# A change to a kernel

A Trainium2 kernel in raw Bass for eight cores. Each change is traced through the code before it is run; then its result is given, and at the end why.

## The inputs

From the reference program:

~~~python
kernel_name = 'mk_hybrid_d1_jaxref_r8_1bf10c'
~~~

The reference program's inputs, by name, type and shape, before any split over the cores:

~~~text
L0_attn_a_x: float32 [4, 1024, 128]
L0_attn_a_W_kv: float32 [128, 32]
L0_attn_a_g_kv: float32 [32]
L0_attn_a_W_kdec: float32 [32, 128]
L0_attn_a_W_vdec: float32 [32, 128]
L0_attn_a_W_q: float32 [128, 64]
L0_attn_a_W_qdec: float32 [64, 128]
L0_attn_a_W_krope: float32 [128, 512]
L0_attn_a_W_qrope: float32 [64, 512]
L0_attn_a_W_o: float32 [128, 128]
L0_attn_b_time_decay: float32 [128]
L0_attn_b_time_first: float32 [128]
L0_attn_b_time_mix: float32 [128]
L0_attn_b_Wk: float32 [128, 128]
L0_attn_b_Wv: float32 [128, 128]
L0_attn_b_Wr: float32 [128, 128]
L0_attn_b_Wo: float32 [128, 128]
L0_ffn_W1: float32 [512, 128]
L0_ffn_b1: float32 [512]
L0_ffn_W2: float32 [128, 512]
L0_ffn_b2: float32 [128]
~~~

## The kernel

This version passes the check below. Parts that the changes do not touch are left out, as marked.

~~~python
import numpy as np
from concourse import mybir
from contextlib import ExitStack
F32 = mybir.dt.float32
F32R = mybir.dt.float32r
BF16 = mybir.dt.bfloat16
ALU = mybir.AluOpType
ACT = mybir.ActivationFunctionType
AX = mybir.AxisListType
NCORES, NBATCH = 8, 4
PER_BATCH = NCORES // NBATCH
P = 128
T, C = 1024, 128
NB = T // P
H = T // 2
HB = H // P
Q = 256
QB = Q // P
NCHUNK = T // Q
NHEAD, HD, ROPE = 16, 8, 32
QR, KVR = 64, 32
G, HG = 4, 4
GW = HG * HD
SCALE = float(1.0 / np.sqrt(np.float32(HD + ROPE)))
RMS_EPS, LN_EPS = 1e-6, 1e-5
NEVER = -3.0e38
HIDDEN = -1.0e30
# ... lines 28 to 33 stand in the diff
VROW = NHEAD * VS + VW - VS + 1
# ... lines 35 to 41 stand in the diff
GROUPS = list(range(G - 1, -1, -1))
STAGES = [(c, g) for c in range(NCHUNK) for g in GROUPS]
NSTAGE = len(STAGES)
STEPS = [(s, j, p) for s, (c, g) in enumerate(STAGES) for j in range(QB * (c + 1)) for p in range(HG // 2)]
NSTEP = len(STEPS)
FIRST_STEP = [STEPS.index((s, 0, 0)) for s in range(NSTAGE)] + [NSTEP]
PIECES = [(s, h, i, k) for s, (c, g) in enumerate(STAGES) for h in range(HG)
          for i in range(QB * c, QB * (c + 1)) for k in range(i // HB + 1)]
NPIECE = len(PIECES)
PIECE_END = [max(n for n, x in enumerate(PIECES) if x[0] == s) + 1 for s in range(NSTAGE)]
# ... lines 52 to 58 stand in the diff
    for name, w in widths.items():
        at[name] = slice(start, start + w)
# ... lines 61 to 69 stand in the diff
JOBS = dict(
    ln=dict(ln=0, ln_apply=3), turn=dict(turn=0, turned=1),
    qT=dict(qT=0, qT_copy=1), kv=dict(kv=0, kv_mean=1), kvT=dict(kv_scale=0, kvT=1, kvT_copy=2),
    content=dict(content=0, content_high=1, content_low=2), v=dict(v=0, v_copy=1), out=dict(out=0, normalise=2),
    heads=dict(heads=0, heads_copy=1), project=dict(project=0, project_add=2),
# ... lines 75 to 90 left out
def rows(u):
    return [("raw", u), ("swapped", u)]
def products(u):
    return [("raw_mul", u), ("swapped_mul", u)]
def make_order():
    at = {n: [] for n in range(NSTEP)}
    def put(n, *tasks):
        for task in tasks:
            for job, behind in jobs_of(task):
                at[min(n + behind, NSTEP - 1)].append(job)
    order = []
    done, turned, split = 0, -1, -1
    def pieces_to(n):
        nonlocal done, turned, split
        while done < min(n, NPIECE):
            order.append(("piece", done))
            done += 1
# ... lines 108 to 142 stand in the diff
        put(end + 3, ("out", s))
        if s % G == G - 1:
# ... lines 145 to 150 stand in the diff
        for tasks, long in ((ffn(u, 1), FFN_STEPS), (rwkv(u), RWKV_STEPS)):
            for task, behind in tasks:
                put(n + behind, task)
# ... lines 154 to 168 stand in the diff
    order += [("gelu_table",)] + straight(ffn(2, 1)[:2]) + [("mlp", 2, 1), ("ffn_out", 2, 1), ("mlp", 1, 2), ("ffn_add", 2, 1)]
    order += straight(rwkv(2)[:4]) + [("rr", 2), ("tanh", 2), ("ffn_out", 1, 2), *straight(rwkv(2)[4:5]), ("ratio", 2), ("ffn_add", 1, 2),
# ... lines 171 to 173 left out
    for job in order:
# ... lines 175 to 179 left out
        else:
# ... lines 181 to 187 stand in the diff
    where, had, before = {}, [0] * NSHARED, None
    holds, open_ = [None] * NSHARED, range(NSHARED)
    last_use = [-1] * NSHARED
    order, emitted = [], set()
    def emit(job):
        nonlocal open_, before
        if job in emitted:
            return
        if job[0] in READ_BY:
# ... lines 197 to 207 left out
            where[job] = (bank, had[bank])
# ... lines 209 to 215 stand in the diff
        order.append(job)
        emitted.add(job)
    for job in jobs:
# ... lines 219 to 225 left out
def ln_rows(name):
    if name.startswith("pro"):
        k = int(name[-1])
# ... lines 229 to 235 stand in the diff
        def sem(name):
            return ctx.enter_context(nc.semaphore(name))
        def under(*buffers):
            with ExitStack() as place:
                return [place.enter_context(nc.sbuf_tensor(name, shape, F32))[:] for name, *shape in buffers]
        hid, xf_even, xf_odd, kmin, ek, kv, w12_sb, above, below, w_own, w_former, wk0, wk, er, mixed = under(
            ("hid", P, NF, H), ("xf_even", P, H), ("xf_odd", P, Q), ("kmin", P, H), ("ek", P, H), ("kv", P, H), ("w12_sb", P, 2, FF),
            ("above", P, FF), ("below", P, FF), ("w_own", P, 3 * C), ("w_former", P, 3 * C),
            ("wk0", P, Q), ("wk", P, Q), ("er", P, Q), ("mixed", P, Q))
        xf = [xf_even, xf_odd]
        w1, w2 = w12_sb[:, 0, :], w12_sb[:, 1, :]
        q_stack = [sb("q0", [P, NHEAD, H], F32R), sb("q1", [P, NHEAD, H], F32R)]
        k_stack = [sb(f"k{i}", [P, NHEAD, H], F32R) for i in range(2)]
# ... lines 249 to 254 stand in the diff
        flag = consts[:, CONST_AT["flag"]]
        ident_b = sb("ident_b", [P, P], BF16)
        future_rows = sb("future_rows", [P, P], BF16)
        future_strip = sb("future_strip", [P, H])
# ... lines 259 to 263 left out
        w_qrope = w_early[Q0:P, EARLY_AT["w_qrope"]]
# ... lines 265 to 268 left out
        xn = sb("xn", [P, HB, C])
        stats = sb("stats", [P, HB, 6])
        mv = sb("mv", [P, HB, 2])
# ... lines 272 to 288 stand in the diff
        m_high = sb("m_high", [2 * HG * QB, P], F32R)
        m_parts = [sb(f"m_parts{i}", [2 * HG * QB, P], F32R) for i in range(2)]
# ... lines 291 to 303 left out
        b1_col = w_late[:, LATE_AT["b1"]]
# ... lines 305 to 312 stand in the diff
        b_ps = [bank(f"b_ps{i}") for i in range(B_RING)]
        acc = bank("acc")
# ... lines 315 to 323 stand in the diff
        pool_set = sem("pool_set")
        full_ = [sem(f"full{i}") for i in range(NSHARED)]
        read_ = [sem(f"read{i}") for i in range(NSHARED)]
        ln_step = sem("ln_step")
        rstd_ready = sem("rstd_ready")
# ... lines 329 to 335 stand in the diff
        col_step, mix_ready, abs_ready = sem("col_step"), sem("mix_ready"), sem("abs_ready")
        scale_step, tern_step = sem("scale_step"), sem("tern_step")
        edge_moved, exp_done = sem("edge_moved"), sem("exp_done")
        state_set, scanned = sem("state_set"), sem("scanned")
        wk0_ready, wk_ready, num_ready, sig_ready = sem("wk0_ready"), sem("wk_ready"), sem("num_ready"), sem("sig_ready")
        rec_ready, gated, mixed_ready = sem("rec_ready"), sem("gated"), sem("mixed_ready")
        stored = sem("stored")
        def full(eng, *use):
            b, n = WHERE[use]
            eng.wait_ge(full_[b], n)
            return shared[b]
        def read(eng, *use):
            b, n = WHERE[use]
            eng.wait_ge(read_[b], n)
# ... lines 350 to 356 stand in the diff
                eng.wait_ge(x_in[int(kind[-1])], 16)
# ... lines 358 to 361 left out
            elif kind.startswith("rwkv"):
                read(eng, "ffn_out", int(u), 1)
# ... lines 364 to 370 stand in the diff
            def take(*use):
                b, n = WHERE[use]
                if n == BEFORE[b] + 1 and b >= PAIRS:
                    pe.wait_ge(probs_ready, NSTEP)
                elif n == BEFORE[b] + 1 and b >= SHARED:
                    pe.wait_ge(max_done, NPIECE)
                elif n > 1:
                    pe.wait_ge(read_[b], n - 1)
                return shared[b]
            def give(ins, *use):
                ins.then_inc(full_[WHERE[use][0]], 1)
# ... lines 382 to 391 left out
                give(nc.tensor.matmul(ps[Q0:P, :], w_q, xT[k], start=True, stop=True), "qT", k)
# ... lines 393 to 410 left out
                give(nc.tensor.matmul(ps[:, :], w, qkvT[k][rows, :], start=True, stop=True), "content", k, x_)
            def values_of(k):
                read(pe, "kvT", k)
                ps = take("v", k)
                for i in range(HB):
                    ins = nc.tensor.matmul(ps[:, i * P:(i + 1) * P], qkvT[k][0:KVR, i * P:(i + 1) * P], w_vdec,
                                           start=True, stop=True)
                give(ins, "v", k)
# ... lines 419 to 440 stand in the diff
                    pe.wait_ge(read_[SHARED + n], BEFORE[SHARED + n])
# ... lines 442 to 449 left out
                give(nc.tensor.transpose(ps[0:2 * HG * QB, 0:P], joined[:, s % 2, :], ident), "maximum", s)
            def step(n):
                s, j, p = STEPS[n]
                c, g = STAGES[s]
                if n == FIRST_STEP[s]:
                    pe.wait_ge(m_in[s % 2], 16 * QB * (s // 2 + 1))
                if n >= B_RING:
                    pe.wait_ge(probs_ready, n - B_RING + 1)
                elif BEFORE[PAIRS + n] > 0:
                    pe.wait_ge(read_[PAIRS + n], BEFORE[PAIRS + n])
                ps = b_ps[n % B_RING]
                diagonal = j - QB * c
                for hh in range(2):
                    h = HG * g + 2 * p + hh
                    ins = nc.tensor.matmul(ps[:, hh * Q:(hh + 1) * Q], k_stack[j // HB][0:NROW, h, j % HB * P:(j % HB + 1) * P],
                                           q_stack[c * Q // H][0:NROW, h, c * Q % H:c * Q % H + Q], start=(hh == 0 or diagonal < 0), stop=diagonal < 0)
                if diagonal >= 0:
                    blocks = ps[:, :].rearrange("p (h q) -> p h q", h=2)[:, :, diagonal * P:(diagonal + 1) * P]
                    ins = nc.tensor.matmul(blocks, ident_b[:], future_rows[:].unsqueeze(1).broadcast_to([P, 2, P]),
                                           start=False, stop=True)
                ins.then_inc(b_full, 1)
# ... lines 471 to 547 left out
            for kind, *at in ORDER:
# ... lines 549 to 560 left out
                elif kind == "v":
# ... lines 562 to 567 stand in the diff
                    piece(*at)
# ... lines 569 to 591 left out
        def _(act):
            def turn(name):
                n = ln_rows(name).stop - ln_rows(name).start
# ... lines 595 to 600 stand in the diff
                    if n >= 2:
                        full(act, "hidden", *FFNS[n - 2], NF - 1)
                    freed(nc.scalar.activation(xf[n % 2][:, 0:W], ps[:, 0:W], ACT.Copy), "turn", name)
                else:
# ... lines 605 to 608 left out
                    else:
                        last = xw[u - 1][:, widths[u - 1]:widths[u - 1] + 1]
                        read(act, "turn", f"rwkv_{u - 1}")
                        nc.scalar.activation(xw[u][:, 0:1], last, ACT.Copy,
                                             scale=flag if u == 1 else 1.0).then_inc(edge_moved, 1)
# ... lines 614 to 616 left out
            def take_kv(k):
                ps = full(act, "kvT", k)
# ... lines 619 to 626 stand in the diff
                    act.wait_ge(pool_set, 4)
                ps = full(act, "v", k)
                dst = v_all[:, k * HB:(k + 1) * HB, 0:NHEAD * VS].rearrange("p i (h d) -> p i h d", d=VS)[:, :, :, 0:HD]
                src = ps[:, :].rearrange("p (i h d) -> p i h d", i=HB, d=HD)
                for i in range(HB):
# ... lines 632 to 649 stand in the diff
                src, dst = b_ps[n % B_RING], probs[:, n % P_RING, :]
                if j == QB * c + 1:
                    src = src[:, :].rearrange("p (h q) -> p h q", h=2)[:, :, P:Q]
                    dst = dst.rearrange("p (h q) -> p h q", h=2)[:, :, P:Q]
                else:
                    src = src[:, :]
                nc.scalar.activation(dst, src, ACT.Exp, scale=SCALE).then_inc(probs_ready, 1)
# ... lines 657 to 691 left out
            def rates():
                act.wait_ge(late_in, 16)
                nc.scalar.activation(rate[:], w_late[:, LATE_AT["decay"]], ACT.Exp).then_inc(col_step, 1)
                act.wait_ge(col_step, 1)
# ... lines 696 to 703 stand in the diff
            for kind, *at in ORDER:
# ... lines 705 to 712 left out
                elif kind == "v_copy":
# ... lines 714 to 720 stand in the diff
                elif kind == "acc":
# ... lines 722 to 733 left out
        def _(dve):
# ... lines 735 to 748 left out
            def apply(name):
# ... lines 750 to 758 left out
                ins.then_inc(ln_step, 1)
            def latent_kv(k):
                ps = full(dve, "kv", k)
                if k > 0:
# ... lines 763 to 771 stand in the diff
                dve.wait_ge(kv_power, k + 1)
# ... lines 773 to 802 stand in the diff
                width = min(P * (i + 1), H * (kh + 1)) - kh * H
# ... lines 804 to 884 left out
            def ratio(u):
                W = widths[u]
                dve.wait_ge(scanned, 2 * u + 2)
                nc.vector.scalar_tensor_tensor(num, kv[:, 0:W], first_w[:, 0:1], skv[u][:, 0:W], ALU.mult, ALU.add).then_inc(num_ready, 1)
# ... lines 889 to 891 left out
                dve.wait_ge(gated, u)
# ... lines 893 to 909 stand in the diff
                    scale_kv(*at)
# ... lines 911 to 914 left out
                elif kind == "swapped_mul":
# ... lines 916 to 923 stand in the diff
                    join(*at)
# ... lines 925 to 948 left out
        def _(pool):
# ... lines 950 to 954 left out
            def kv_root(half):
# ... lines 956 to 965 stand in the diff
                nc.gpsimd.tensor_scalar(unmix[:], mix_col, -1.0, 1.0, ALU.mult, ALU.add).then_inc(mix_ready, 1)
                pool.wait_ge(mix_ready, 1)
                w = w_late[:, LATE_AT["wk"].start:LATE_AT["wr"].stop]
                nc.gpsimd.tensor_scalar(w_own, w, mix_col, None, ALU.mult).then_inc(mix_ready, 1)
                nc.gpsimd.tensor_scalar(w_former, w, unmix[:, 0:1], None, ALU.mult).then_inc(mix_ready, 1)
# ... lines 971 to 974 left out
                    def step(k, ins):
                        ins.then_inc(tern_step, 1)
                        pool.wait_ge(tern_step, 5 * m + k)
# ... lines 978 to 989 left out
            def gate(u):
                read(pool, "rr", u)
                nc.gpsimd.tensor_scalar(er, er, 0.5, 0.5, ALU.mult, ALU.add).then_inc(sig_ready, 1)
                pool.wait_ge(sig_ready, u)
                pool.wait_ge(num_ready, u)
                nc.gpsimd.tensor_tensor(num, num, er, ALU.mult).then_inc(gated, 1)
            def flag_rows():
                for half in range(2):
# ... lines 998 to 1003 stand in the diff
            nc.gpsimd.memset(v_all[:], 1.0).then_inc(pool_set, 1)
            pool.wait_ge(pool_set, 3)
            for kind, *at in ORDER:
# ... lines 1007 to 1010 left out
                elif kind == "kv_mean":
# ... lines 1012 to 1017 stand in the diff
                    ternary()
                elif kind == "scan" and at[0] > 0:
                    weight_sum(*at)
                elif kind == "ratio":
# ... lines 1022 to 1042 stand in the diff
                for i in range(QB):
                    at = c * Q % H + i * P
# ... lines 1045 to 1050 stand in the diff
            def store(u):
                start, n = UNITS[u]
                read(sp, "ffn_out", u, 2)
# ... lines 1054 to 1067 stand in the diff
                    store(*at)
            sp.wait_ge(stored, 16 * 2)
def rope_tables(first):
    inv_freq = 1.0 / 10000.0 ** (np.arange(0, ROPE, 2, dtype=np.float32) / ROPE)
    freqs = np.outer(np.arange(T, dtype=np.float32), inv_freq)
    emb = np.concatenate([freqs, freqs], -1).astype(np.float32)
# ... lines 1074 to 1084 stand in the diff
    less = np.full((2, NHEAD, H), -1.0)
    return np.stack([hide, less, less]).astype(np.float32), np.stack([suffix, prefix])[None].astype(np.float32)
def at_rows(a, start):
    blank = lambda n: np.zeros((n, a.shape[1]), a.dtype)
    return np.concatenate([blank(start), a, blank(P - start - a.shape[0])], 0)
def by_number(w, d, heads):
    return w.reshape(w.shape[0], -1, heads, d).transpose(0, 1, 3, 2).reshape(w.shape)
# ... lines 1092 to 1094 left out
def kernel(L0_attn_a_x, L0_attn_a_W_kv, L0_attn_a_g_kv, L0_attn_a_W_kdec, L0_attn_a_W_vdec, L0_attn_a_W_q, L0_attn_a_W_qdec,
# ... lines 1096 to 1098 left out
    import concourse.bacc as bacc
    from concourse.bass_utils import run_bass_kernel_spmd
# ... lines 1101 to 1107 stand in the diff
                            host(L0_attn_a_W_o)], 1)
    late = np.concatenate([host(w).T for w in (L0_attn_b_Wk, L0_attn_b_Wv, L0_attn_b_Wr, L0_attn_b_Wo)]
# ... lines 1110 to 1114 left out
    same = {"early": np.ascontiguousarray(early), "late": np.ascontiguousarray(late),
            "w12": np.ascontiguousarray(np.stack([w1, w2], 1))}
    in_maps = []
    for core in range(NCORES):
        b, half = divmod(core, PER_BATCH)
        first = half == 0
# ... lines 1121 to 1129 stand in the diff
    r = run_bass_kernel_spmd(nc, in_maps, core_ids=list(range(NCORES)))
    y = np.empty((NBATCH, T, C), np.float32)
    for core in range(NCORES):
        b, half = divmod(core, PER_BATCH)
        y[b, half * H:(half + 1) * H] = r.results[core]["out"].transpose(1, 0, 2).reshape(H, C)
    return y
~~~

## The check

Each version is built for the chip and then run in the instruction-level simulator with its race detector on. The run must end, and the outputs must be finite and agree with the reference within bounds. A version can fail by a data race, a semaphore race, a deadlock, NaN or inf, wrong values, a read of memory that it has not written, or a refusal by the build. The simulator fills memory that was never written with NaN and refuses most reads of bytes that still belong to an earlier tile.

## Change 1, to the kernel above

~~~diff
--- before.py
+++ after.py
@@ -28,6 +28,8 @@
 Q_LOW, K_HIGH, Q_HIGH, K_LOW = range(4)
 HIGH, LOW = (Q_HIGH, K_HIGH), (Q_LOW, K_LOW)
 NTERM = 3 * (HD + ROPE)
+PICK_AT = (2, 0), (1, 3)
+N_PICK = (4 * HG + 2) * ROPE
 FLAG_ROW, M_ROW, NROW = NTERM, NTERM + 1, NTERM + 3
 VS = HD + 1
 VW = 32
@@ -35,7 +37,9 @@
 FF = 4 * C
 NF = FF // P
 K_CLAMP, K_EPS = 60.0, 1e-16
-SHARED, A_RING, B_RING, P_RING, T_RING = 3, 2, 2, 6, 3
+SHARED, A_RING, B_RING, P_RING = 3, 2, 2, 6
+NUNIT, MOVED = 4 * G, 2 * G
+ACT_HEADS = 3
 PAIRS = SHARED + A_RING
 NSHARED = PAIRS + B_RING
 Q0 = P - QR
@@ -52,7 +56,7 @@
 UNITS = [(0, HB), (HB, QB), (HB + QB, QB)]
 RW = P + P // 2
 EARLY = dict(w_kv=KVR, w_q=QR, w_dec=P, w_vdec=P, w_qrope=G * RW, w_krope=G * RW, w_o=C)
-CONST = dict(ident=P, future=P, future_t=P, low_mask=1, flag=1, g=1)
+CONST = dict(ident=P, future_t=P, low_mask=1, flag=1, g=1)
 LATE = dict(wk=C, wv=C, wr=C, wo=C, b1=NF, decay=1, first=1, mix=1, b2=C)
 def columns(widths):
     at, start = {}, 0
@@ -61,9 +65,10 @@
         start += w
     return at, start
 EARLY_AT, N_EARLY = columns(EARLY)
+N_FIRST = EARLY_AT["w_qrope"].start
 CONST_AT, N_CONST = columns(CONST)
 LATE_AT, N_LATE = columns(LATE)
-NPLACE = 6
+NTERMS = 3
 LEAD = 12
 TURN_BEHIND = 2
 SPLIT_BEHIND = 2
@@ -108,35 +113,40 @@
             if done in PIECE_END:
                 order.append(("join", PIECE_END.index(done)))
             if done >= PIECE_END[turned + 1] + TURN_BEHIND or done == NPIECE:
-                turned += 1
-                order.append(("maximum", turned))
+                settle("maximum")
             if split < turned and (done >= PIECE_END[split + 1] + TURN_BEHIND + SPLIT_BEHIND or done == NPIECE):
-                split += 1
-                order.append(("split", split))
+                settle("split")
+    def settle(kind):
+        nonlocal turned, split
+        if kind == "maximum" and turned + 1 < NSTAGE and done >= PIECE_END[turned + 1]:
+            turned += 1
+            order.append(("maximum", turned))
+        elif kind == "split" and split < turned:
+            split += 1
+            order.append(("split", split))
+    def tick(t, *early):
+        out = rows(t) if t < NUNIT and t not in early else []
+        if t > 0:
+            out += [("high", t - 1), ("low", t - 1)]
+        if t < NUNIT:
+            out += products(t)
+        for u in early:
+            out += rows(u) if u > t else []
+        if 0 < t <= MOVED:
+            for h in range(HG):
+                out += [("restack", t - 1, h), ("stacked", t - 1, h)]
+        elif t > MOVED:
+            out.append(("fill", t - 1))
+        return out
     order += straight([(("ln", "pro0"), 0)]) + [
-        ("flag_rows",), ("turn", "pro0"), ("turned", "pro0"), ("qT", 0), ("kv", 0), ("qT_copy", 0), ("kv_mean", 0),
-        *rows(0), *rows(1), *products(0), ("kv_scale", 0), ("kvT", 0), *products(1), ("high", 0), ("low", 0), ("kvT_copy", 0),
-        *rows(2), ("content", 0, 0), ("content", 0, 1), ("content_high", 0, 0), ("high", 1), ("low", 1), ("fill", 0),
-        ("content_high", 0, 1), *products(2), ("content_low", 0, 0), ("content_low", 0, 1), *rows(3),
-        *rows(4), ("masks",), ("v", 0), ("v_copy", 0), ("ln", "pro1")]
-    between = {3: [("ln_apply", "pro1")], 4: [("turn", "pro1"), ("turned", "pro1")], 5: [("qT", 1), ("kv", 1), ("qT_copy", 1), ("kv_mean", 1)],
-               7: [("kv_scale", 1), ("kvT", 1), ("kvT_copy", 1)], 8: [("content", 1, 0), ("content_high", 1, 0)],
-               9: [("content_low", 1, 0), ("content", 1, 1), ("content_high", 1, 1)], 10: [("content_low", 1, 1), ("v", 1), ("v_copy", 1)],
-               11: [("content_fill", 1)]}
-    for u in range(3, 16):
-        order += products(u) + [("high", u - 1), ("low", u - 2)]
-        if u % 2:
-            order.append(("fill", u // 2 - 1))
-        if u == 4:
-            order.append(("content_fill", 0))
-        order += between.get(u, [])
-        if u == 12:
-            order.append(("maxima",))
-        if u + 2 < 16:
-            order += rows(u + 2)
-        if u >= 13:
-            pieces_to(4 * (u - 12))
-    order += [("high", 15), ("low", 14), ("low", 15), ("fill", 7), ("setup",)]
+        ("flag_rows",), ("turn", "pro0"), ("turned", "pro0"), ("kv", 0), ("kv_mean", 0), ("qT", 0), ("qT_copy", 0),
+        *rows(0), ("raw_mul", 0), ("kv_scale", 0), ("kvT", 0), ("swapped_mul", 0), ("kvT_copy", 0), *rows(1),
+        ("content", 0, 1), ("content", 0, 0), ("content_high", 0, 1), ("content_high", 0, 0), ("content_low", 0, 1),
+        ("content_low", 0, 0), ("content_fill",), *tick(1, 1, 2), ("maxima",), *tick(2, 2, 3), ("v", 0), ("v_copy", 0)]
+    pieces_to(PIECE_END[0] // 2)
+    order += tick(3, 3)
+    pieces_to(PIECE_END[0])
+    order.append(("pairs",))
     for s, (c, g) in enumerate(STAGES[:-1]):
         end = FIRST_STEP[s + 1]
         put(end + 2, ("acc", s))
@@ -145,6 +155,8 @@
             put(end + 6, ("heads", c))
             put(end + 8, ("project", c))
     n = FIRST_STEP[8] + 2
+    put(n - 12, ("late_load",))
+    put(n - 2, ("rates",))
     put(n, ("ternary_load",), ("mix_weights",))
     put(n + 6, ("ternary",))
     for u, n in ((0, FIRST_STEP[8] + 24), (1, FIRST_STEP[12] + 12)):
@@ -154,15 +166,44 @@
             n += long
     for task, behind in ffn(1, 2)[:2]:
         put(n - 1 + behind, task)
-    for n, (s, j, p) in enumerate(STEPS):
+    half_one = {
+        2: ([("ln", "pro1")], []),
+        3: ([("ln_apply", "pro1")], [("turn", "pro1"), ("turned", "pro1"), ("kv", 1), ("kv_mean", 1), ("qT", 1), ("qT_copy", 1)]),
+        4: ([("kv_scale", 1), ("kvT", 1), ("kvT_copy", 1)],
+            [("content", 1, 1), ("content_high", 1, 1), ("content_low", 1, 1), ("content", 1, 0), ("content_high", 1, 0), ("content_low", 1, 0)]),
+        5: ([("v", 1), ("v_copy", 1)], [])}
+    for t in range(2 * (G + 2), NUNIT + 1):
+        at[FIRST_STEP[G] + 1 + 5 * (t - 2 * (G + 2))] += tick(t)
+    def step(n):
+        order.extend(at[n])
+        order.append(("step", n))
+        if n % 2 == 1 and n > 1:
+            order.append(("values", (n - 3) // 2))
+    for k in range(2, G + 2):
+        s = k - 2
+        begin, end = half_one[k]
+        settle("maximum")
+        order += tick(2 * k)
+        settle("split")
+        order += begin
+        pieces_to(PIECE_END[s] + HG)
+        order += tick(2 * k + 1)
+        if k == 2:
+            order.append(("setup",))
+        for n in range(FIRST_STEP[s], FIRST_STEP[s + 1]):
+            step(n)
+            pieces_to(min(PIECE_END[s] + HG + 2 * (n - FIRST_STEP[s] + 1), PIECE_END[s + 1]))
+        order += end
+    settle("maximum")
+    pieces_to(PIECE_END[G] + HG)
+    settle("split")
+    for n in range(FIRST_STEP[G], NSTEP):
+        s = STEPS[n][0]
         steps = FIRST_STEP[s + 1] - FIRST_STEP[s]
         local = n - FIRST_STEP[s]
         more = PIECE_END[s + 1] - PIECE_END[s] if s + 1 < NSTAGE else 0
-        pieces_to(PIECE_END[s] + LEAD + more * local // steps)
-        order += at[n]
-        order.append(("step", n))
-        if n % 2 == 1 and n > 1:
-            order.append(("values", (n - 3) // 2))
+        pieces_to(min(PIECE_END[s] + LEAD + more * local // steps, done + 3 if s == G else NPIECE))
+        step(n)
     last = NSTAGE - 1
     order += [("values", NSTEP // 2 - 1), ("steps_done",)]
     order += straight([((kind, at_), 0) for kind, at_ in (("acc", last), ("out", last), ("heads", NCHUNK - 1), ("project", NCHUNK - 1))])
@@ -181,7 +222,7 @@
             spread.append(job)
     return spread
 READ_BY = dict(
-    raw="raw_mul", swapped="swapped_mul", turn="turned", qT="qT_copy", kv="kv_mean", kvT="kvT_copy", content="content_low",
+    raw="raw_mul", swapped="swapped_mul", restack="stacked", turn="turned", qT="qT_copy", kv="kv_mean", kvT="kvT_copy", content="content_low",
     v="v_copy", maximum="split", out="normalise", heads="heads_copy", project="project_add", abs_sum="scales", hidden="gelu",
     ffn_out="ffn_add", rk="clamp", rv="kv_mul", rr="tanh", rwkv_out="rwkv_add")
 def place(jobs):
@@ -209,7 +250,7 @@
             holds[bank], last_use[bank] = job, len(order)
         elif job[0] == "maxima":
             open_, before = [*range(SHARED), *range(PAIRS, NSHARED)], list(had)
-        elif job[0] == "setup":
+        elif job[0] == "pairs":
             open_, before[PAIRS:] = range(SHARED), had[PAIRS:]
         elif job[0] == "steps_done":
             open_ = range(NSHARED)
@@ -229,7 +270,7 @@
         return slice(k * HB, (k + 1) * HB)
     start, n = UNITS[int(name[-1])]
     return slice(start, start + n)
-def build_program(nc, x, rope_table, k_rows, q_row, const, early, late, w12, out):
+def build_program(nc, x, rope_table, k_rows, q_row, const, future, head_picks, early, late, w12, out):
     with ExitStack() as ctx:
         def sb(name, shape, dt=F32):
             return ctx.enter_context(nc.sbuf_tensor(name, shape, dt))
@@ -249,6 +290,8 @@
         table = sb("table", [P, 2, T])
         consts = sb("consts", [P, N_CONST])
         w_early = sb("w_early", [P, N_EARLY])
+        with nc.sbuf_tensor("pick", [P, N_PICK], F32R) as place:
+            pick = place[:]
         w_late = sb("w_late", [P, N_LATE])
         ident = consts[:, CONST_AT["ident"]]
         low_mask = consts[0:2 * HG * QB, CONST_AT["low_mask"]]
@@ -272,17 +315,17 @@
         var_eps = sb("var_eps", [P, HB])
         rstd = sb("rstd", [P, HB])
         half_neg = sb("half_neg", [P, HB])
-        oT, heads, headsT = under(("oT", P, Q), ("heads", P, QB, C), ("headsT", P, Q))
-        prefix_xT = sb("prefix_xT", [P, H])
+        oT, heads, headsT = (sb(n, [P, Q])[:] for n in ("oT", "heads", "headsT"))
+        heads = heads.rearrange("p (i c) -> p i c", i=QB)
         qkvT = [sb(f"qkvT{k}", [P, H])[:] for k in range(2)]
         probs = sb("probs", [P, P_RING, 2 * Q])
         kvn = sb("kvn", [P, HB, KVR])
-        kv_square = sb("kv_square", [P, HB, KVR])
+        kv_square = xn[:, :, 0:KVR]
         kv_sum, kv_mean, kv_rms = (sb(n, [P, HB]) for n in ("kv_sum", "kv_mean", "kv_rms"))
         cont = sb("cont", [P, 4, H], F32R)
-        rope = [sb(f"rope{i}", [P, 4, H], F32R) for i in range(2)]
-        turned_by, swapped = probs[:, 0:T_RING, :], probs[:, T_RING:T_RING + 2, :]
-        xT = [prefix_xT[:], probs[:, T_RING + 2, :]]
+        (rope_f,) = under(("rope_f", P, 8, H))
+        rope = sb("rope", [P, 8, H], F32R)
+        xT = [rope_f[:, 6, :], qkvT[0]]
         v_all = sb("v_all", [P, NB, VROW])
         mx = sb("mx", [P, 2, HG * QB])
         joined = sb("joined", [P, 2, 2 * HG * QB])
@@ -305,8 +348,8 @@
         b2_row = w_late[0:1, LATE_AT["b2"]]
         mix_col = w_late[:, LATE_AT["mix"]]
         w_out = w_late[:, LATE_AT["wo"]]
-        rate, decay, first_w, unmix, eps_col, table_col = (
-            sb(n, [P, 1]) for n in ("rate", "decay", "first_w", "unmix", "eps_col", "table_col"))
+        small = sb("small", [P, 6])
+        rate, decay, first_w, unmix, eps_col, table_col = (small[:, n:n + 1] for n in range(6))
         def bank(name):
             return ctx.enter_context(nc.psum_tensor(name, [P, H], F32))
         a_ps = [bank(f"a_ps{i}") for i in range(A_RING)]
@@ -315,9 +358,10 @@
         shared = [bank(f"shared{i}") for i in range(SHARED)] + a_ps + b_ps
         x_in = [sem(f"x{k}_in") for k in range(2)]
         const_in, early_in, late_in, w12_in = sem("const_in"), sem("early_in"), sem("late_in"), sem("w12_in")
-        table_in, rows_in = sem("table_in"), sem("rows_in")
-        cont_in = [sem(f"cont{k}_in") for k in range(2)]
-        fill_in = [sem(f"fill{f}_in") for f in range(2 * G)]
+        table_in, rows_in = [sem(f"table{k}_in") for k in range(2)], sem("rows_in")
+        early_rope_in, mask_in, picks_in = sem("early_rope_in"), sem("mask_in"), sem("picks_in")
+        cont_in = [sem(f"cont{g}_in") for g in range(G)]
+        fill_in = {u: sem(f"fill{u}_in") for u in range(MOVED, NUNIT)}
         m_in = [sem(f"m{i}_in") for i in range(2)]
         masks_ready = sem("masks_ready")
         set_up = sem("set_up")
@@ -329,7 +373,7 @@
         kv_step, kv_power = sem("kv_step"), sem("kv_power")
         cont_rounded = sem("cont_rounded")
         rope_added, rope_rounded = sem("rope_added"), sem("rope_rounded")
-        rope_low = [sem(f"rope_low{i}") for i in range(T_RING)]
+        rope_low = sem("rope_low")
         a_full, max_done, max_joined, max_rounded = sem("a_full"), sem("max_done"), sem("max_joined"), sem("max_rounded")
         b_full, probs_ready, pv_done = sem("b_full"), sem("probs_ready"), sem("pv_done")
         acc_out, rsum_ready = sem("acc_out"), sem("rsum_ready")
@@ -350,7 +394,28 @@
         def freed(ins, *use):
             ins.then_inc(read_[WHERE[use][0]], 1)
         def rope_unit(u):
-            return u // (2 * G), GROUPS[u // 2 % G], u % 2
+            return u // (2 * G), GROUPS[u // 2 % G], 1 - u % 2
+        def rope_slot(u):
+            return u % 3 if u < MOVED else u % 4
+        def rope_parts(u):
+            slot = rope_slot(u)
+            return rope[:, 2 * slot, :], rope[:, 2 * slot + 1, :]
+        def rope_plain(u):
+            slot = rope_slot(u)
+            return rope_f[:, 2 * slot, :], rope_f[:, 2 * slot + 1, :]
+        def content_rows(half, g, x_):
+            stack = (q_stack if x_ == 0 else k_stack)[half]
+            for n, part in enumerate((Q_HIGH, Q_HIGH, Q_LOW) if x_ == 0 else (K_HIGH, K_LOW, K_HIGH)):
+                start = NTERMS * ROPE + HD * n
+                yield (stack[start:start + HD, HG * g:HG * (g + 1), :].bitcast(F32),
+                       cont[HG * HD * g:HG * HD * (g + 1), part, :].bitcast(F32))
+        def slot_free(eng, u):
+            if 3 <= u < MOVED:
+                full(eng, "restack", u - 3, HG - 1)
+            elif MOVED <= u < MOVED + 3:
+                full(eng, "restack", (6, 7, 5)[u - MOVED], HG - 1)
+            elif u >= MOVED + 4:
+                eng.wait_ge(fill_in[u - 4], 16 * 2 * NTERMS)
         def x_ready(eng, name):
             kind, _, u = name.partition("_")
             if kind.startswith("pro"):
@@ -364,7 +429,7 @@
             else:
                 read(eng, "rwkv_out", int(u))
         def low_made(eng, u):
-            eng.wait_ge(rope_low[u % T_RING], u // T_RING + 1)
+            eng.wait_ge(rope_low, u + 1)
         block = ctx.enter_context(nc.Block())
         @block.tensor
         def _(pe):
@@ -419,22 +484,38 @@
             def rope_rows(kind, u):
                 k, g, x_ = rope_unit(u)
                 read(pe, "qT" if x_ == 0 else "turn", k if x_ == 0 else f"pro{k}")
+                if u == 0 and kind == "raw":
+                    pe.wait_ge(early_rope_in, 16)
                 w, src = (w_qrope, qkvT[k][Q0:P, :]) if x_ == 0 else (w_krope, xT[k])
                 ps = take(kind, u)
                 start = g * RW + (P // 2 if kind == "swapped" else 0)
                 give(nc.tensor.matmul(ps[:, :], w[:, start:start + P], src, start=True, stop=True), kind, u)
+            def restack(u, h):
+                k, g, x_ = rope_unit(u)
+                if u == 0 and h == 0:
+                    pe.wait_ge(picks_in, 16)
+                if h == 0:
+                    low_made(pe, u)
+                ps = take("restack", u, h)
+                high, low = rope_parts(u)
+                for n, part in enumerate((high, low)):
+                    start = (4 * h + PICK_AT[x_][n]) * ROPE
+                    ins = nc.tensor.matmul(ps[0:3 * ROPE, :], pick[:, start:start + 3 * ROPE], part, start=n == 0, stop=n == 1)
+                give(ins, "restack", u, h)
             def piece(n):
                 s, h, i, kh = PIECES[n]
                 c, g = STAGES[s]
                 if n == 0:
                     pe.wait_ge(rows_in, 16 * 4)
-                    pe.wait_ge(cont_in[0], 16 * NPLACE)
                 if n == 0 or PIECES[n - 1][0] != s:
                     if c == 0:
-                        pe.wait_ge(fill_in[s], 16 * NPLACE)
+                        pe.wait_ge(cont_in[g], 16 * 2 * NTERMS)
                     elif c == NCHUNK // 2:
-                        pe.wait_ge(fill_in[s - G], 16 * NPLACE)
-                        pe.wait_ge(cont_in[1], 16 * NPLACE)
+                        for u in (MOVED + 2 * (s - 2 * G), MOVED + 2 * (s - 2 * G) + 1):
+                            pe.wait_ge(fill_in[u], 16 * 2 * NTERMS)
+                if c == 0 and i == 0:
+                    for u in (2 * s, 2 * s + 1):
+                        read(pe, "restack", u, h)
                 if n >= A_RING:
                     pe.wait_ge(max_done, n - A_RING + 1)
                 elif BEFORE[SHARED + n] > 0:
@@ -562,6 +643,8 @@
                     values_of(*at)
                 elif kind in ("raw", "swapped"):
                     rope_rows(kind, *at)
+                elif kind == "restack":
+                    restack(*at)
                 elif kind == "setup":
                     pe.wait_ge(masks_ready, 2)
                 elif kind == "piece":
@@ -595,6 +678,8 @@
                 W = n * P
                 ps = full(act, "turn", name)
                 if name.startswith("pro"):
+                    if name == "pro1":
+                        full(act, "swapped", MOVED - 1)
                     freed(nc.scalar.activation(xT[int(name[-1])], ps[:, :], ACT.Copy), "turn", name)
                 elif name.startswith("ffn"):
                     n = FFNS.index((int(name[-1]), int(name[3])))
@@ -619,8 +704,9 @@
                 freed(nc.scalar.activation(qkvT[k][0:KVR, :], ps[0:KVR, :], ACT.Copy, scale=g_col), "kvT", k)
             def content_high(k, x_):
                 ps = full(act, "content", k, x_)
-                if k == 1 and x_ == 0:
-                    act.wait_ge(cont_in[0], 16 * NPLACE)
+                if k == 1 and x_ == 1:
+                    for g in range(G):
+                        act.wait_ge(cont_in[g], 16 * 2 * NTERMS)
                 nc.scalar.activation(cont[:, HIGH[x_], :], ps[:, :], ACT.Copy).then_inc(cont_rounded, 1)
             def set_v(k):
                 if k == 0:
@@ -632,18 +718,17 @@
                     ins = nc.scalar.activation(dst[:, i], src[:, i], ACT.Copy)
                 freed(ins, "v", k)
             def rope_high(u):
+                high, low = rope_parts(u)[0], rope_plain(u)[1]
+                act.wait_ge(rope_added, u + 1)
+                nc.scalar.activation(high, low, ACT.Copy).then_inc(rope_rounded, 1)
+            def stacked(u, h):
                 k, g, x_ = rope_unit(u)
-                f = u // 2
-                act.wait_ge(rope_added, u + 1)
-                if f >= 2:
-                    act.wait_ge(fill_in[f - 2], 16 * NPLACE)
-                nc.scalar.activation(rope[f % 2][:, HIGH[x_], :], turned_by[:, u % T_RING, :], ACT.Copy).then_inc(rope_rounded, 1)
+                ps = full(act, "restack", u, h)
+                dst = (q_stack if x_ == 0 else k_stack)[k][0:3 * ROPE, HG * g + h, :]
+                freed(nc.scalar.activation(dst, ps[0:3 * ROPE, :], ACT.Copy), "restack", u, h)
             def step(n):
                 s, j, p = STEPS[n]
                 c, g = STAGES[s]
-                if n == 0:
-                    for u in range(4 * G - T_RING, 4 * G):
-                        low_made(act, u)
                 act.wait_ge(b_full, n + 1)
                 if n >= P_RING:
                     act.wait_ge(pv_done, (n - P_RING) // 2 + 1)
@@ -696,8 +781,9 @@
                 nc.scalar.activation(decay[:], rate[:], ACT.Exp, scale=-1.0).then_inc(col_step, 1)
                 nc.scalar.activation(first_w[:], w_late[:, LATE_AT["first"]], ACT.Exp).then_inc(col_step, 1)
             act.dma_start(consts[:], const).then_inc(const_in, 16)
-            act.dma_start(w_early[:], early).then_inc(early_in, 16)
-            act.dma_start(w_late[:], late).then_inc(late_in, 16)
+            act.dma_start(w_early[:, 0:N_FIRST], early[:, 0:N_FIRST]).then_inc(early_in, 16)
+            act.dma_start(w_early[:, N_FIRST:N_EARLY], early[:, N_FIRST:N_EARLY]).then_inc(early_rope_in, 16)
+            act.dma_start(future_strip[:, H - P:H], future).then_inc(mask_in, 16)
             act.wait_ge(const_in, 16)
             nc.scalar.activation(ident_b[:], ident, ACT.Copy).then_inc(masks_ready, 1)
             nc.scalar.activation(future_rows[:], consts[:, CONST_AT["future_t"]], ACT.Copy).then_inc(masks_ready, 1)
@@ -714,7 +800,9 @@
                     set_v(*at)
                 elif kind == "high":
                     rope_high(*at)
-                elif kind == "setup":
+                elif kind == "stacked" and at[1] < ACT_HEADS:
+                    stacked(*at)
+                elif kind == "rates":
                     rates()
                 elif kind == "step":
                     step(*at)
@@ -763,9 +851,9 @@
                     full(dve, "kvT", k - 1)
                 freed(nc.vector.tensor_copy(kvn[:].rearrange("p i r -> p (i r)"), ps[:, 0:HB * KVR]), "kv", k)
                 read(dve, "kv", k)
-                nc.vector.tensor_tensor(kv_square[:], kvn[:], kvn[:], ALU.mult).then_inc(kv_step, 1)
+                nc.vector.tensor_tensor(kv_square, kvn[:], kvn[:], ALU.mult).then_inc(kv_step, 1)
                 dve.wait_ge(kv_step, 4 * k + 1)
-                nc.vector.tensor_reduce(kv_sum[:], kv_square[:], AX.X, ALU.add).then_inc(kv_step, 1)
+                nc.vector.tensor_reduce(kv_sum[:], kv_square, AX.X, ALU.add).then_inc(kv_step, 1)
                 dve.wait_ge(kv_step, 4 * k + 2)
                 nc.vector.tensor_scalar(kv_mean[:], kv_sum[:], 1.0 / KVR, RMS_EPS, ALU.mult, ALU.add).then_inc(kv_step, 1)
             def scale_kv(k):
@@ -773,30 +861,32 @@
                 nc.vector.tensor_tensor(kvn[:], kvn[:], kv_rms[:].unsqueeze(2).broadcast_to([P, HB, KVR]),
                                         ALU.mult).then_inc(kv_step, 1)
             def content_low(k, x_):
-                dve.wait_ge(cont_rounded, 2 * k + x_ + 1)
+                dve.wait_ge(cont_rounded, 2 * k + 2 - x_)
                 ps = full(dve, "content", k, x_)
                 freed(nc.vector.tensor_tensor(cont[:, LOW[x_], :], ps[:, :], cont[:, HIGH[x_], :].bitcast(F32),
                                               ALU.subtract), "content", k, x_)
             def raw_product(u):
                 cols = slice(u // (2 * G) * H, (u // (2 * G) + 1) * H)
-                if u == 0:
-                    dve.wait_ge(table_in, 16)
+                if u % MOVED == 0:
+                    dve.wait_ge(table_in[u // MOVED], 16)
                 ps = full(dve, "raw", u)
-                if u >= T_RING:
-                    low_made(dve, u - T_RING)
-                freed(nc.vector.tensor_tensor(turned_by[:, u % T_RING, :], ps[:, :], table[:, 0, cols], ALU.mult), "raw", u)
+                slot_free(dve, u)
+                high, low = rope_plain(u)
+                freed(nc.vector.tensor_tensor(low, ps[:, :], table[:, 0, cols], ALU.mult), "raw", u)
             def swapped_product(u):
                 cols = slice(u // (2 * G) * H, (u // (2 * G) + 1) * H)
                 ps = full(dve, "swapped", u)
-                if u > 1:
-                    dve.wait_ge(rope_added, u - 1)
-                freed(nc.vector.tensor_tensor(swapped[:, u % 2, :], ps[:, :], table[:, 1, cols], ALU.mult), "swapped", u)
+                high, low = rope_plain(u)
+                freed(nc.vector.tensor_tensor(high, ps[:, :], table[:, 1, cols], ALU.mult), "swapped", u)
             def rope_rest(u):
+                high, low = rope_parts(u)
+                dve.wait_ge(rope_rounded, u + 1)
+                nc.vector.tensor_tensor(low, rope_plain(u)[1], high.bitcast(F32), ALU.subtract).then_inc(rope_low, 1)
+            def stacked(u, h):
                 k, g, x_ = rope_unit(u)
-                parts = rope[u // 2 % 2]
-                dve.wait_ge(rope_rounded, u + 1)
-                nc.vector.tensor_tensor(parts[:, LOW[x_], :], turned_by[:, u % T_RING, :], parts[:, HIGH[x_], :].bitcast(F32),
-                                        ALU.subtract).then_inc(rope_low[u % T_RING], 1)
+                ps = full(dve, "restack", u, h)
+                dst = (q_stack if x_ == 0 else k_stack)[k][0:3 * ROPE, HG * g + h, :]
+                freed(nc.vector.tensor_copy(dst, ps[0:3 * ROPE, :]), "restack", u, h)
             def piece(n):
                 s, h, i, kh = PIECES[n]
                 c, g = STAGES[s]
@@ -893,17 +983,12 @@
                 if u > 1:
                     full(dve, "rwkv_out", u - 1)
                 nc.vector.tensor_tensor(mixed, num, wk, ALU.mult).then_inc(mixed_ready, 1)
-            def masks():
-                dve.wait_ge(const_in, 16)
-                nc.vector.tensor_copy(future_strip[:, H - P:H], consts[:, CONST_AT["future"]]).then_inc(set_up, 1)
             nc.vector.memset(future_strip[:, 0:H - P], 0.0).then_inc(set_up, 1)
             for kind, *at in ORDER:
                 if kind == "ln":
                     layer_norm(*at)
                 elif kind == "ln_apply":
                     apply(*at)
-                elif kind == "masks":
-                    masks()
                 elif kind == "kv_mean":
                     latent_kv(*at)
                 elif kind == "kv_scale":
@@ -916,8 +1001,11 @@
                     swapped_product(*at)
                 elif kind == "low":
                     rope_rest(*at)
+                elif kind == "stacked" and at[1] >= ACT_HEADS:
+                    stacked(*at)
                 elif kind == "maxima":
-                    dve.wait_ge(set_up, 2)
+                    dve.wait_ge(set_up, 1)
+                    dve.wait_ge(mask_in, 16)
                 elif kind == "piece":
                     piece(*at)
                 elif kind == "join":
@@ -956,10 +1044,23 @@
                 pool.wait_ge(kv_step, 4 * half + 3)
                 nc.gpsimd.tensor_tensor(kv_rms[:], kv_mean[:], half_neg[:], ALU.pow).then_inc(kv_power, 1)
             def rope_sum(u):
-                t = turned_by[:, u % T_RING, :]
+                high, low = rope_plain(u)
                 read(pool, "raw", u)
                 read(pool, "swapped", u)
-                nc.gpsimd.tensor_tensor(t, t, swapped[:, u % 2, :], ALU.add).then_inc(rope_added, 1)
+                nc.gpsimd.tensor_tensor(low, low, high, ALU.add).then_inc(rope_added, 1)
+            def fill(u):
+                half, g, x_ = rope_unit(u)
+                low_made(pool, u)
+                high, low = rope_parts(u)
+                dst = (q_stack if x_ == 0 else k_stack)[half]
+                for n, part in enumerate((high, high, low) if x_ == 0 else (low, high, high)):
+                    rows = dst[ROPE * n:ROPE * (n + 1), HG * g:HG * (g + 1), :]
+                    pool.dma_start(rows.bitcast(F32), part.bitcast(F32)).then_inc(fill_in[u], 16)
+                if u == MOVED:
+                    for x in range(2):
+                        read(pool, "content", half, x)
+                for rows, part in content_rows(half, g, x_):
+                    pool.dma_start(rows, part).then_inc(fill_in[u], 16)
             def mix_weights():
                 pool.wait_ge(b_full, FIRST_STEP[G * NCHUNK // 2])
                 pool.wait_ge(late_in, 16)
@@ -998,6 +1099,7 @@
                     pool.dma_start(k_stack[half][FLAG_ROW:NROW, :, :], k_rows[:, half].bitcast(F32R)).then_inc(rows_in, 16)
                     row = q_stack[half][FLAG_ROW:FLAG_ROW + 1, :, :]
                     pool.dma_start(row, q_row[:, half].bitcast(F32R)).then_inc(rows_in, 16)
+            pool.dma_start(pick, head_picks.bitcast(F32R)).then_inc(picks_in, 16)
             nc.gpsimd.memset(ones[:], 1.0).then_inc(pool_set, 1)
             nc.gpsimd.memset(half_neg[:], -0.5).then_inc(pool_set, 1)
             nc.gpsimd.memset(eps_col[:], K_EPS).then_inc(pool_set, 1)
@@ -1012,6 +1114,8 @@
                     kv_root(*at)
                 elif kind == "swapped_mul":
                     rope_sum(*at)
+                elif kind == "fill":
+                    fill(*at)
                 elif kind == "mix_weights":
                     mix_weights()
                 elif kind == "scales":
@@ -1022,21 +1126,13 @@
                     gate(*at)
         @block.sync
         def _(sp):
-            def stack(half, heads_, parts, start, d, landed):
-                for n, (a, b) in enumerate(((Q_HIGH, K_HIGH), (Q_HIGH, K_LOW), (Q_LOW, K_HIGH))):
-                    rows = slice(start + d * n, start + d * (n + 1))
-                    sp.dma_start(q_stack[half][rows, heads_, :].bitcast(F32), parts[:, a, :].bitcast(F32)).then_inc(landed, 16)
-                    sp.dma_start(k_stack[half][rows, heads_, :].bitcast(F32), parts[:, b, :].bitcast(F32)).then_inc(landed, 16)
-            def fill(f):
-                half, g = f // G, GROUPS[f % G]
-                low_made(sp, 2 * f)
-                low_made(sp, 2 * f + 1)
-                heads_ = slice(HG * g, HG * (g + 1))
-                stack(half, heads_, rope[f % 2][:], 0, ROPE, fill_in[f])
-            def content_fill(half):
+            def content_fill():
                 for x_ in range(2):
-                    read(sp, "content", half, x_)
-                stack(half, slice(0, NHEAD), cont[:], 3 * ROPE, HD, cont_in[half])
+                    read(sp, "content", 0, x_)
+                for g in GROUPS:
+                    for x_ in range(2):
+                        for rows, part in content_rows(0, g, x_):
+                            sp.dma_start(rows, part).then_inc(cont_in[g], 16)
             def maximum(s):
                 c, g = STAGES[s]
                 read(sp, "maximum", s)
@@ -1045,6 +1141,9 @@
                     dst = q_stack[c * Q // H][M_ROW:M_ROW + 2, HG * g:HG * (g + 1), at:at + P]
                     src = m_parts[s % 2][i * 2 * HG:(i + 1) * 2 * HG, :]
                     sp.dma_start(dst.bitcast(F32), src.bitcast(F32)).then_inc(m_in[s % 2], 16)
+            def late_load():
+                full(sp, "restack", MOVED - 1, HG - 1)
+                sp.dma_start(w_late[:], late).then_inc(late_in, 16)
             def ternary_load():
                 sp.wait_ge(b_full, FIRST_STEP[G * NCHUNK // 2])
                 sp.dma_start(w12_sb, w12).then_inc(w12_in, 16)
@@ -1054,14 +1153,15 @@
                 sp.dma_start(out[:, start - HB:start - HB + n, :], xs[:, start:start + n, :]).then_inc(stored, 16)
             for k in range(2):
                 sp.dma_start(xs[:, k * HB:(k + 1) * HB, :], x[:, k * HB:(k + 1) * HB, :]).then_inc(x_in[k], 16)
-            sp.dma_start(table[:], rope_table).then_inc(table_in, 16)
+                cols = slice(k * H, (k + 1) * H)
+                sp.dma_start(table[:, :, cols], rope_table[:, :, cols]).then_inc(table_in[k], 16)
             for kind, *at in ORDER:
-                if kind == "fill":
-                    fill(*at)
-                elif kind == "content_fill":
+                if kind == "content_fill":
                     content_fill(*at)
                 elif kind == "split":
                     maximum(*at)
+                elif kind == "late_load":
+                    late_load()
                 elif kind == "ternary_load":
                     ternary_load()
                 elif kind == "store":
@@ -1074,11 +1174,16 @@
     sign = np.where(np.arange(ROPE) < ROPE // 2, -1.0, 1.0).astype(np.float32)[:, None]
     whole = np.stack([np.repeat(np.cos(emb).T, HG, 0), np.repeat(np.sin(emb).T * sign, HG, 0)], 1).astype(np.float32)
     return whole if not first else np.concatenate([whole[:, :, 0:H], whole[:, :, 0:H]], 2)
+def future_mask():
+    return np.where(np.arange(P)[None, :] > np.arange(P)[:, None], NEVER, 0.0).astype(np.float32)
+def head_picks():
+    one = by_number(np.eye(P), HG, ROPE).reshape(P, HG, 1, ROPE)
+    zero = np.zeros((P, HG, 2, ROPE))
+    return np.concatenate([np.concatenate([zero, one, one], 2).reshape(P, -1), zero[:, 0].reshape(P, -1)], 1).astype(np.float32)
 def constants(first, g_kv):
-    future = np.where(np.arange(P)[None, :] > np.arange(P)[:, None], NEVER, 0.0)
     low_mask = np.where(np.arange(P) // HG % 2 == 0, 0.0, -1.0)[:, None]
     flag = np.full((P, 1), 0.0 if first else 1.0)
-    return np.concatenate([np.eye(P), future, future.T, low_mask, flag, at_rows(g_kv, 0)], 1).astype(np.float32)
+    return np.concatenate([np.eye(P), future_mask().T, low_mask, flag, at_rows(g_kv, 0)], 1).astype(np.float32)
 def stack_rows(first):
     prefix, suffix = np.ones((NHEAD, H)), np.zeros((NHEAD, H))
     hide = np.stack([prefix * (HIDDEN if first else 0.0), suffix])
@@ -1101,7 +1206,7 @@
     host = lambda a: np.asarray(a)
     col = lambda a: np.asarray(a).reshape(-1, 1)
     x = host(L0_attn_a_x)
-    q_dec, k_dec = (by_number(host(w), HD, NHEAD) for w in (L0_attn_a_W_qdec, L0_attn_a_W_kdec))
+    q_dec, k_dec = (by_number(host(w), HD, HG) for w in (L0_attn_a_W_qdec, L0_attn_a_W_kdec))
     w_dec = np.concatenate([at_rows(k_dec, 0)[0:Q0], q_dec], 0)
     early = np.concatenate([host(L0_attn_a_W_kv), host(L0_attn_a_W_q), w_dec, at_rows(host(L0_attn_a_W_vdec), 0),
                             at_rows(rope_weights(host(L0_attn_a_W_qrope)), Q0), rope_weights(host(L0_attn_a_W_krope)),
@@ -1121,9 +1226,9 @@
         rows = np.concatenate([x[b, 0:H], x[b, half * H:(half + 1) * H]], 0)
         k_rows, q_row = stack_rows(first)
         in_maps.append({"x": np.ascontiguousarray(rows.reshape(NB, P, C).transpose(1, 0, 2)), "rope_table": rope_tables(first),
-                        "k_rows": k_rows, "q_row": q_row, "const": constants(first, col(L0_attn_a_g_kv)), **same})
+                        "k_rows": k_rows, "q_row": q_row, "const": constants(first, col(L0_attn_a_g_kv)), "future": future_mask(), "head_picks": head_picks(), **same})
     nc = bacc.Bacc("TRN2", target_bir_lowering=False, num_devices=NCORES)
-    names = ("x", "rope_table", "k_rows", "q_row", "const", "early", "late", "w12")
+    names = ("x", "rope_table", "k_rows", "q_row", "const", "future", "head_picks", "early", "late", "w12")
     aps = [nc.dram_tensor(n, in_maps[0][n].shape, F32, kind="ExternalInput").ap() for n in names]
     out = nc.dram_tensor("out", (P, HB, C), F32, kind="ExternalOutput").ap()
     build_program(nc, *aps, out)
~~~

### Trace

1. Hunks in order.
- Constants: `PICK_AT`, `N_PICK`, `NUNIT=16`, `MOVED=8`, `ACT_HEADS=3`; `T_RING` and `NPLACE` go, `NTERMS=3` comes.
- `CONST` loses `future`; `EARLY` gets a split point, `N_FIRST`.
- `make_order`: `settle`, `tick`, new prologue, `half_one`, `late_load`, `rates`, `pairs`.
- `READ_BY` gains `restack`; `place` closes the b banks at `pairs`.
- SBUF: `pick` under `w_late`; `rope_f` under `rope`; `xT` in `rope_f[:, 6]` and `qkvT[0]`; `kv_square` in `xn`; `oT`, `heads`, `headsT` on their own; `small`.
- Semaphores: `table_in` x2, `cont_in` x4, `fill_in` for units 8..15, one `rope_low`, `early_rope_in`, `mask_in`, `picks_in`.
- PE `restack` and new piece waits; ACT/DVE `stacked`; rope chain in place; Pool `fill`; SP `content_fill`, `late_load`, halved table load.
- Host: masks, picks, decoder weights in groups of `HG`.

2. Space: `oT`, `heads` and `headsT` add 3072 B. `prefix_xT` (2048), `kv_square` (512) and the `future` column block (512) go. `rope` stays 16 KiB, and `small` is no larger than six columns. Net growth is about zero. `pick` is 576*4 = 2304 B, `w_late` 647*4 = 2588 B, so the overlay fits. Four semaphores are added net; nothing printed comes near 256.

3. Does the pick matrix place the terms correctly? `by_number(np.eye(P), HG, ROPE)` gives head h, dim r a one at partition 4r+h; the table's `np.repeat(..., HG, 0)` uses the same layout. Each head holds blocks [0,0,1,1]. For q, high starts at block 4h+2 and sees 1,1,0 (next head's zero); low starts at 4h and sees 0,0,1: high, high, low. For k, high from 4h+1 sees 0,1,1; low from 4h+3 sees 1,0,0: low, high, high. The last window is 480..576, equal to `N_PICK`. Products are qh*kl, qh*kh, ql*kh, and Pool's `fill` uses the same lists. Values agree.

4. Content: `by_number(w, HD, HG)` puts group g at columns 32g + 4d + h, and `content_rows` moves partitions 32g..32g+31 into `stack[start:start+8, 4g:4g+4]`, element for element. Starts 96, 104, 112 end at 120 = `NTERM`. Terms pair qh/kh, qh/kl, ql/kh. `cont_rounded` wants 2k+2-x_: 1, 2, 3, 4 in the order (0,1),(0,0),(1,1),(1,0), which is the emitted order.

5. Rope chain in one slot, u=0: DVE writes low (raw), then high (swapped); Pool waits for both `read`s and sums into low; ACT waits `rope_added` 1 and rounds low into high; DVE waits `rope_rounded` 1 and writes low minus high. The aliased `rope_f` and `rope` coincide because `sb("rope", ...)` of equal size follows `under`. Each link has a semaphore, including the overwrite of high after Pool's read.

6. Slot reuse. u=3: slot 0, last used by unit 0; `full(eng, "restack", u - 3, HG - 1)`. u=8,9,10 take slots 0,1,2, last used by 6, 7, 5, exactly the tuple `(6, 7, 5)`. u=11 takes slot 3 without a wait, and its high is `xT[0]`. Does PE still read that? Last readers are rows 0, 2, 4 and 6; DVE's `full(dve, "raw", 11)` comes from a later matmul, and the Trainium skill's TensorE page says matmuls complete in program order. Consistent.

7. `xT[1]` is `qkvT[0]`. ACT waits `full(act, "swapped", MOVED - 1)`; PE issues content 0 and v 0 earlier, and rows(7) in tick(7), before `turn pro1` at the end of k=3. The old q and kv rows are dead.

8. `kv_square` in `xn`: DVE writes it after `full(dve, "kv", k)`, which follows the transposes that read `xn`. The reduce is passed by `kv_step` 4k+2 before DVE later applies pro1. No overlap remains.

9. `pick` against `w_late`: SP waits `full(sp, "restack", MOVED - 1, HG - 1)`, the last matmul to use `pick`, before loading. `late_load` sits at step 38 and `rates` at 48 (FIRST_STEP[8]=48), which waits `late_in`. The `pick` load itself is waited at u=0, h=0. It is a float32r load issued from Pool, the casting queue by the Trainium skill's DMA page.

10. Deadlock around tick(9): Pool's `fill(8)` waits for content half 1, emitted only at the end of k=4, after the steps of stage 2. Does anything between need later Pool work? `kv_root(1)` came at the end of k=3; kv_scale 1, pieces, joins and steps 8..11 use no Pool job after `fill(8)`. ACT's `content_high(1,1)` needs `cont_in[g]` 96 each, from SP's early `content_fill`. Then content lands and Pool continues; products(12) at step 17 wait for fill 8 from tick 9. No cycle.

11. Stages 0..3: units 2s and 2s+1. Stage 0 pieces follow restack 0 (tick 1) and 1 (tick 2); stage 1 follows 3 (tick 4); stage 2 follows 5 (tick 6); stage 3 follows 7 (tick 8). The `i == 0` piece of each head waits `read` for both, covering i=1 and chunk 1 on PE. Stage 8 pieces enter around step 29; fills 8, 9 are in ticks 9, 10. Stage 11 needs fill 15, in tick 16 at step 37, well before its pieces.

12. Scheduler counts: at k=2 `done` is 8 = PIECE_END[0], so maximum 0 and split 0 precede step 0. At k=3 done is 16, and so on; after k=5 done is 40, maximum 4 settles, and split 4 is emitted inside `pieces_to` at 44. At NPIECE, maximum 15 then split 15. Each once.

13. Banks: rows(2) may sit in a_ps at `maxima`, but their products are in tick(2) before the pieces, and PE waits `read_[SHARED + n]`. Rows(3) may sit in b_ps; tick(3) frees them before `pairs`, and step 0 and 1 wait `BEFORE`. Restack's two matmuls start/accumulate in one owned bank over the same 96 rows, so zeros are added exactly.

14. Removed waits: DVE's `const_in` in `masks` is gone. Printed code shows `low_mask` only as a definition. A split on DVE would be ordered through `full("maximum")`, whose transpose uses `ident`; PE's `const_in` wait is not printed. `future_strip` is covered by `set_up` 1 and `mask_in` 16 at `maxima`. `early_rope_in` is waited at raw 0, before every rope weight.

15. Now kv precedes qT, and content x_=1 precedes x_=0. The waits at the heads of those PE functions are left out, so whether each waits for its own operand cannot be read; nothing printed shows a lack.

16. Weighing: no fault was found. The riskiest new access is the load of `w_late` over `pick`, closed by `full(sp, "restack", MOVED - 1, HG - 1)`; next is the slot rotation, closed by `slot_free`. The residual risk is the reordered kv/qT waits in unseen lines. The forecast is a pass.

Verdict before the run: it passes the check (chance of passing: 82 in 100).

### Result

The version passed the check. It also gave the right result on a Trainium2 chip.

## Why change 1 passed

A near version read memory that it had not written, or went out of bounds:

~~~text
RuntimeError: Attempt to read data for sbuf tensor pick (id: 29) accessed memory that's potentially conflicting with
  - picks (line 281, 
~~~

From that version to this one:

~~~diff
--- before.py
+++ after.py
@@ -291,5 +291,4 @@
         consts = sb("consts", [P, N_CONST])
         w_early = sb("w_early", [P, N_EARLY])
-        (picks,) = under(("picks", P, N_PICK))
         with nc.sbuf_tensor("pick", [P, N_PICK], F32R) as place:
             pick = place[:]
@@ -786,5 +785,4 @@
             act.dma_start(w_early[:, N_FIRST:N_EARLY], early[:, N_FIRST:N_EARLY]).then_inc(early_rope_in, 16)
             act.dma_start(future_strip[:, H - P:H], future).then_inc(mask_in, 16)
-            act.dma_start(picks, head_picks).then_inc(picks_in, 16)
             act.wait_ge(const_in, 16)
             nc.scalar.activation(ident_b[:], ident, ACT.Copy).then_inc(masks_ready, 1)
@@ -1102,4 +1100,5 @@
                     row = q_stack[half][FLAG_ROW:FLAG_ROW + 1, :, :]
                     pool.dma_start(row, q_row[:, half].bitcast(F32R)).then_inc(rows_in, 16)
+            pool.dma_start(pick, head_picks.bitcast(F32R)).then_inc(picks_in, 16)
             nc.gpsimd.memset(ones[:], 1.0).then_inc(pool_set, 1)
             nc.gpsimd.memset(half_neg[:], -0.5).then_inc(pool_set, 1)
~~~

The most fragile access is PE's `restack` read of `pick`. Its bytes must have been written under that name before `pe.wait_ge(picks_in, 16)` passes. `pool.dma_start(pick, head_picks.bitcast(F32R)).then_inc(picks_in, 16)` does this: same tensor, same semaphore.

The near version placed an F32 buffer with `(picks,) = under(("picks", P, N_PICK))` on the bytes where `pick` is allocated next, and filled it by `act.dma_start(picks, head_picks)`. The semaphore order was the same. The simulator still refused the read of `pick` as "potentially conflicting with - picks". That rule comes from the message and the stated check: most reads must not meet bytes that still belong to another tensor's write, and this read of `pick` is one of them.

The move to Pool fits the float32r name: the Trainium skill's DMA page says a float32r destination always casts, and that casts go through SWDGE only.

The `rope_f`/`rope` alias survives because ACT rewrites `high` and DVE rewrites `low` through `rope_parts` before PE or a `fill` reads them as `rope`. The later overlay by `w_late` is ordered by `full(sp, "restack", MOVED - 1, HG - 1)`.

The near version on a chip: not run; its bytes, zeros and ones, are likely the same.

The trace in hindsight. The forecast was right. Steps 6, 9 and 10 carry most of the weight: slot reuse by `(6, 7, 5)`, the last use of `pick` before `late_load` at step 38, and the Pool wait for content half 1 without a cycle. Recounted: 576 columns make 2304 B under 2588 B, and `fill_in` reaches 96.

The gap is in steps 5 and 9: they order the aliased bytes but never ask under which tensor name each was last written, which is what the near version broke. Step 9 does mention that the float32r load is issued from Pool.

Steps 14 and 15 rest on left-out waits for `const_in`, kv and qT; the clean run settles those doubts for the simulator.

To carry over. Where a change lays two named SBUF buffers on the same bytes, check for each read that those bytes were last written through the name being read, not only that a semaphore orders the two.
